# A change to a kernel

A Trainium2 kernel in Tile. Each change is traced through the code before it is run; then its result is given, and at the end why.

## The inputs

From the reference program:

~~~python
kernel_name = 'mk_flamingo_gated_d1_seqx_r4_4e5f4d'
~~~

The reference program's inputs, by name, type and shape:

~~~text
x: float32 [8, 256, 512]
ctx_2048: float32 [8, 256, 512]
mask_BxS2_bk0: bool [8, 256]
g_xattn: float32 [1]
g_ffn: float32 [1]
L0_ffn_w_router: float32 [8, 512]
L0_ffn_w_gate: float32 [8, 192, 512]
L0_ffn_w_up: float32 [8, 192, 512]
L0_ffn_w_down: float32 [8, 512, 192]
~~~

## The kernel

This version passes the check below.

~~~python
import math
from contextlib import ExitStack
import concourse.bass as bass
import concourse.tile as tile
from concourse import mybir
from concourse.masks import make_identity
from concourse._compat import with_exitstack
FP = mybir.dt.float32
I32 = mybir.dt.int32
U32 = mybir.dt.uint32
AF = mybir.ActivationFunctionType
ALU = mybir.AluOpType
AX = mybir.AxisListType
PSUM = bass.MemoryType.PSUM
DRAM = bass.MemoryType.DRAM
PE, DVE, ACT, POOL, SP = (getattr(mybir.EngineType, n) for n in ("PE", "DVE", "Activation", "Pool", "SP"))
P = 128
B, S, D, M = 8, 256, 512, 256
E, I = 8, 192
T = B * S
TT = S // P
NT = T // P
HC = D // P
MC = M // P
IH = I // 2
EJ = E + 1
NL = 2 * EJ
LT = T // P
NQ = NT + E - 1
Q2 = 32
NS = Q2 + NQ
CV = 64
NP = B // 2
N0 = NT + 3
EPS = 1e-5
SC = 1.0 / math.sqrt(D)
BIG = 1e30
@with_exitstack
def gated_xattn_moe(ctx: ExitStack, tc: tile.TileContext, x, xT, ctxn, ctxT, mask, maskT, g_x, g_f, wr, wgu, wd, out):
    nc = tc.nc
    const = ctx.enter_context(tc.tile_pool(name="const", bufs=1))
    wp = ctx.enter_context(tc.tile_pool(name="w", bufs=1))
    xp = ctx.enter_context(tc.tile_pool(name="x", bufs=NT))
    cp = ctx.enter_context(tc.tile_pool(name="ctx", bufs=3))
    wk = ctx.enter_context(tc.tile_pool(name="work", bufs=1))
    sm_ = ctx.enter_context(tc.tile_pool(name="small", bufs=4))
    rt = ctx.enter_context(tc.tile_pool(name="route", bufs=1))
    ps = ctx.enter_context(tc.tile_pool(name="ps", bufs=8, space=PSUM))
    dr = ctx.enter_context(tc.tile_pool(name="dr", bufs=1, space=DRAM))
    apart = []
    def make(pool, size, tag, bufs, shape, name):
        if not apart:
            return pool.tile(shape, FP, tag=tag, bufs=bufs, name=name)
        key = "bank" if tag == "ps" else name.split("_")[0]
        if key not in apart[0]:
            apart[0][key] = pool.tile([P, size], FP, tag=tag, bufs=bufs, name=name)
        n = math.prod(shape[1:])
        v = apart[0][key][0:shape[0], 0:n]
        return v if len(shape) == 2 else v.rearrange("p (a b) -> p a b", a=shape[1])
    def row(shape, name):
        return make(wk, 512, "row", 12, shape, name)
    def half(shape, name):
        return make(wk, 256, "half", 8, shape, name)
    def chunks(shape, name):
        return make(wk, 512, "xT", 4, shape, name)
    def bank(shape, name):
        return make(ps, 512, "ps", 8, shape, name)
    ident = const.tile([P, P], FP, name="ident")
    make_identity(nc, ident)
    ones = const.tile([P, P], FP, name="ones")
    nc.gpsimd.memset(ones, 1.0)
    halves = const.tile([P, 2], FP, name="halves")
    nc.gpsimd.memset(halves[:, 0:1], 0.5)
    nc.gpsimd.memset(halves[:, 1:2], -0.5)
    mhalf = halves[:, 1:2]
    warm = const.tile([P, 2], FP, name="warm")
    nc.scalar.activation(warm, halves, AF.Exp)
    slot = const.tile([P, CV], FP, name="slot")
    nc.gpsimd.iota(slot, pattern=[[1, CV]], base=0, channel_multiplier=0, allow_small_or_imprecise_dtypes=True)
    mval = const.tile([P, MC], FP, name="mval")
    nc.gpsimd.iota(mval, pattern=[[P, MC]], base=0, channel_multiplier=1, allow_small_or_imprecise_dtypes=True)
    mk0 = const.tile([P, B, MC], FP, name="mk0")
    nc.gpsimd.memset(mk0, 0.0)
    goff = const.tile([P, NP], FP, name="goff")
    for h in range(2):
        nc.gpsimd.iota(goff[h * CV:(h + 1) * CV, :], pattern=[[2 * M, NP]], base=h * M, channel_multiplier=0,
                       allow_small_or_imprecise_dtypes=True)
    below = const.tile([P, P], FP, name="below")
    nc.gpsimd.affine_select(out=below, in_=ones, pattern=[[1, P]], compare_op=ALU.is_gt, fill=0.0,
                            base=0, channel_multiplier=-1)
    rest = const.tile([P, P], FP, name="rest")
    nc.gpsimd.affine_select(out=rest, in_=ones, pattern=[[-1, P]], compare_op=ALU.is_ge, fill=0.0,
                            base=0, channel_multiplier=1)
    ecol = const.tile([P, 2, EJ], FP, name="ecol")
    nc.gpsimd.iota(ecol, pattern=[[0, 2], [1, EJ]], base=0, channel_multiplier=0, allow_small_or_imprecise_dtypes=True)
    lbase = const.tile([1, NL], FP, name="lbase")
    nc.gpsimd.iota(lbase, pattern=[[T, NL]], base=0, channel_multiplier=0, allow_small_or_imprecise_dtypes=True)
    ltile = const.tile([P, NL], FP, name="ltile")
    nc.gpsimd.iota(ltile, pattern=[[-LT, NL]], base=0, channel_multiplier=0, allow_small_or_imprecise_dtypes=True)
    nc.gpsimd.tensor_scalar(ltile[:, E:EJ], ltile[:, E:EJ], float(Q2), None, ALU.add)
    keep = const.tile([P, NL], FP, name="keep")
    nc.gpsimd.memset(keep, 1.0)
    nc.gpsimd.memset(keep[:, E:EJ], 0.0)
    qv = const.tile([P, 1], FP, name="qv")
    nc.gpsimd.iota(qv, pattern=[[0, 1]], base=0, channel_multiplier=1, allow_small_or_imprecise_dtypes=True)
    iw = const.tile([P, NT, 2, 4], FP, name="iw")
    nc.gpsimd.memset(iw, 0.0)
    nc.gpsimd.iota(iw[:, :, :, 0], pattern=[[P, NT], [0, 2]], base=0, channel_multiplier=1,
                   allow_small_or_imprecise_dtypes=True)
    none = const.tile([P, NL * LT, 4], FP, name="none")
    nc.gpsimd.memset(none, 0.0)
    nc.gpsimd.memset(none[:, :, 0:1], float(T))
    prs = [[const.tile([P, 2, CV], FP, name=f"pr_{h}_{t}") for t in range(TT)] for h in range(2)]
    for h in range(2):
        for t in range(TT):
            nc.gpsimd.memset(prs[h][t], 0.0)
    mk8 = const.tile([P, B, MC], maskT.dtype, name="mk8")
    nc.sync.dma_start(out=mk8, in_=maskT)
    xs = [xp.tile([P, D], FP, tag="xt", name=f"x_{i}") for i in range(NT)]
    xTs = []
    def load_batch(b):
        t = cp.tile([P, HC, S], FP, tag="xT", bufs=3, name=f"xT_{b}")
        nc.sync.dma_start(out=t, in_=xT[b])
        xTs.append(t)
        for i in range(b * TT, (b + 1) * TT):
            nc.sync.dma_start(out=xs[i], in_=x[i * P:(i + 1) * P, :])
    load_batch(0)
    gates = const.tile([P, 2], FP, name="gates")
    nc.sync.dma_start(out=gates[:, 0:1], in_=g_x.unsqueeze(0).broadcast_to([P, 1]))
    nc.sync.dma_start(out=gates[:, 1:2], in_=g_f.unsqueeze(0).broadcast_to([P, 1]))
    tg = const.tile([P, 2], FP, name="tg")
    hg = const.tile([P, 1], FP, name="hg")
    wr_sb = wp.tile([P, HC, E], FP, name="wr_sb")
    nc.sync.dma_start(out=wr_sb, in_=wr)
    load_batch(1)
    load_batch(2)
    GU, DN = HC * 2 * I, 2 * D
    wgu_sb = wp.tile([P, E * GU], FP, name="wgu_sb")
    wd_sb = wp.tile([IH, E * DN], FP, name="wd_sb")
    def load_expert(e):
        nc.sync.dma_start(out=wgu_sb[:, e * GU:(e + 1) * GU], in_=wgu[:, e * GU:(e + 1) * GU])
        nc.sync.dma_start(out=wd_sb[:, e * DN:(e + 1) * DN], in_=wd[:, e * DN:(e + 1) * DN])
    xn_d = dr.tile([T + 1, D], FP, name="xn_d")
    acc_d = dr.tile([T + 1, D], FP, name="acc_d")
    list_d = dr.tile([NL * T, 4], FP, name="list_d")
    mx = rt.tile([P, NT, 8], FP, name="mx")
    ix = rt.tile([P, NT, 8], U32, name="ix")
    rank = bank([P, NL], "rank")
    KEEP = {}
    spacer = const.tile([1, 1], FP, name="spacer")
    def stats(src, nm):
        st = sm_.tile([P, 6], FP, tag="st", name=f"st_{nm}")
        nc.vector.bn_stats(st, src)
        mv = sm_.tile([P, 2], FP, tag="mv", name=f"mv_{nm}")
        nc.vector.bn_aggr(mv, st)
        return mv
    def turned(src, nm):
        pt = bank([P, HC, P], f"pt_{nm}")
        for c in range(HC):
            nc.tensor.transpose(pt[:, c, :], src[:, c * P:(c + 1) * P], ident)
        dst = chunks([P, HC, P], f"xT_{nm}")
        nc.scalar.copy(dst, pt)
        return dst
    cnt = rt.tile([P, B], FP, name="cnt")
    vgt = rt.tile([P, B], FP, name="vgt")
    many = rt.tile([1, 1], I32, name="many")
    gid = rt.tile([P, NP], U32, name="gid")
    cns = [cp.tile([P, D], FP, name=f"cn_{p}", tag="cn", bufs=NP) for p in range(NP)]
    cTs = {}
    def m_find():
        mkf = rt.tile([P, B, MC], FP, name="mkf")
        nc.vector.tensor_copy(mkf, mk8)
        nc.vector.tensor_copy(mk0[:, :, 1], mkf[:, :, 0])
        pos = rt.tile([P, B, MC], FP, name="mpos")
        nc.vector.tensor_scalar(pos, mkf, -1000.0, 1000.0, ALU.mult, ALU.add)
        pm = bank([P, 2, B, MC], "pm")
        nc.tensor.matmul(pm[:, 0], lhsT=below, rhs=mkf, start=True, stop=False)
        nc.tensor.matmul(pm[:, 0], lhsT=ones, rhs=mk0, start=False, stop=True)
        nc.tensor.matmul(pm[:, 1], lhsT=ones, rhs=mkf, start=True, stop=True)
        nc.vector.tensor_tensor(pos, pos, pm[:, 0], ALU.add)
        pidx = bank([P, NP], "pidx")
        posv = pos.rearrange("p (n h) c -> p n c h", h=2)
        for p in range(NP):
            oh = sm_.tile([P, MC, 2, CV], FP, tag="oh", bufs=2, name=f"oh_{p}")
            nc.vector.tensor_tensor(oh, slot.unsqueeze(1).unsqueeze(1).broadcast_to([P, MC, 2, CV]),
                                    posv[:, p].unsqueeze(3).broadcast_to([P, MC, 2, CV]), ALU.is_equal)
            for c in range(MC):
                nc.tensor.matmul(pidx[:, p:p + 1], lhsT=oh[:, c].rearrange("p h v -> p (h v)"), rhs=mval[:, c:c + 1],
                                 start=(c == 0), stop=(c == MC - 1))
            nc.vector.tensor_tensor(gid[:, p:p + 1], pidx[:, p:p + 1], goff[:, p:p + 1], ALU.add)
            nc.gpsimd.indirect_dma_start(out=cns[p], out_offset=None, in_=ctxn.rearrange("b m d -> (b m) d"),
                                         in_offset=bass.IndirectOffsetOnAxis(ap=gid[:, p:p + 1], axis=0))
        nc.vector.tensor_reduce(cnt, pm[:, 1], AX.X, ALU.add)
        most = rt.tile([P, 1], FP, name="most")
        nc.vector.tensor_reduce(most, cnt, AX.X, ALU.max)
        nc.vector.tensor_copy(many, most[0:1, :])
        nc.vector.tensor_scalar(most, most, float(CV), None, ALU.is_le)
        nc.vector.tensor_scalar(vgt, cnt, 1.0, most, ALU.min, ALU.mult)
        nc.scalar.activation(tg, gates, AF.Tanh)
        nc.vector.tensor_scalar(hg, tg[:, 1:2], 0.5, None, ALU.mult)
        nc.vector.tensor_scalar(vgt, vgt, tg[:, 0:1], None, ALU.mult)
    def m_turn(p):
        mv = stats(cns[p], f"c{p}")
        nc.vector.tensor_scalar(mv[:, 0:1], mv[:, 0:1], -1.0, None, ALU.mult)
        g = row([P, D], f"cc_{p}")
        nc.scalar.activation(g, cns[p], AF.Identity, bias=mv[:, 0:1])
        pt = bank([P, HC, P], f"pt_c{p}")
        for c in range(HC):
            nc.tensor.transpose(pt[:, c, :], g[:, c * P:(c + 1) * P], ident)
        cTs[p] = cp.tile([P, HC, 2, CV], FP, name=f"cT_{p}", tag="cT", bufs=2)
        nc.scalar.copy(cTs[p].rearrange("p c h v -> p c (h v)"), pt)
    def m_hide(b):
        neg = sm_.tile([P, CV], FP, tag="neg", bufs=2, name=f"neg_{b}")
        nc.vector.tensor_scalar(neg, slot, cnt[:, b:b + 1], -BIG, ALU.is_ge, ALU.mult)
        KEEP["neg", b] = neg
    def long_way():
        cT = wgu_sb[:, 0:HC * M].rearrange("p (c m) -> p c m", c=HC)
        cn = wgu_sb[:, HC * M:HC * M + MC * D].rearrange("p (c d) -> p c d", c=MC)
        mk = rt.tile([P, M], mask.dtype, name="mk")
        one = {k: rt.tile([P, n], FP, name=k) for k, n in
               (("l_st", 6), ("l_mv", 2), ("l_rs", 1), ("l_vg", 1), ("l_nmx", 1), ("l_den", 1))}
        mv, rs, vg, nmx, den = (one[k] for k in ("l_mv", "l_rs", "l_vg", "l_nmx", "l_den"))
        for b in range(B):
            nc.gpsimd.dma_start(out=mk, in_=mask[b:b + 1, :].broadcast_to([P, M]))
            nc.gpsimd.dma_start(out=cT, in_=ctxT[b])
            nc.gpsimd.dma_start(out=cn, in_=ctxn[b].rearrange("(c p) d -> p c d", p=P))
            neg = half([P, M], "ln")
            nc.vector.tensor_scalar(neg, mk, -1.0, BIG, ALU.add, ALU.mult)
            nc.vector.tensor_reduce(vg, mk, AX.X, ALU.max)
            nc.vector.tensor_mul(vg, vg, tg[:, 0:1])
            for i in range(b * TT, (b + 1) * TT):
                nc.vector.bn_stats(one["l_st"], xs[i])
                nc.vector.bn_aggr(mv, one["l_st"])
                nc.vector.tensor_scalar(mv[:, 1:2], mv[:, 1:2], EPS, None, ALU.add)
                nc.gpsimd.tensor_tensor(rs, mv[:, 1:2], mhalf, ALU.pow)
                xa = row([P, D], "lx")
                nc.vector.tensor_scalar(xa, xs[i], mv[:, 0:1], rs, ALU.subtract, ALU.mult)
                xaT = turned(xa, "l")
                psc = bank([P, M], "psc_l")
                for c in range(HC):
                    nc.tensor.matmul(psc, lhsT=xaT[:, c, :], rhs=cT[:, c, :], start=(c == 0), stop=(c == HC - 1))
                sc = half([P, M], "ls")
                nc.vector.tensor_tensor_reduce(sc, psc, neg, -SC, BIG, ALU.add, ALU.min, nmx)
                pr = half([P, M], "lp")
                nc.scalar.activation(pr, sc, AF.Exp, bias=nmx, scale=-1.0, accum_out=den)
                nc.vector.reciprocal(den, den)
                nc.vector.tensor_mul(den, den, vg)
                ppt = bank([P, MC, P], "ppt_l")
                for c in range(MC):
                    nc.tensor.transpose(ppt[:, c, :], pr[:, c * P:(c + 1) * P], ident)
                prT = half([P, MC, P], "lt")
                nc.scalar.copy(prT, ppt)
                pav = bank([P, D], "pav_l")
                for c in range(MC):
                    nc.tensor.matmul(pav, lhsT=prT[:, c, :], rhs=cn[:, c, :], start=(c == 0), stop=(c == MC - 1))
                nc.vector.scalar_tensor_tensor(xs[i], pav, den, xs[i], ALU.mult, ALU.add)
    def a_stats(i):
        mv = stats(xs[i], f"a{i}")
        nc.vector.tensor_scalar(mv[:, 1:2], mv[:, 1:2], EPS, None, ALU.add)
        rs = sm_.tile([P, 1], FP, tag="rs", name=f"rs_{i}")
        nc.gpsimd.tensor_tensor(rs, mv[:, 1:2], mhalf, ALU.pow)
        KEEP["rs", i] = rs
    def a_scores(i):
        b, t = divmod(i, TT)
        p, h = divmod(b, 2)
        psc = bank([P, CV], f"psc_{i}")
        for c in range(HC):
            nc.tensor.matmul(psc, lhsT=xTs[b][:, c, t * P:(t + 1) * P], rhs=cTs[p][:, c, h, :],
                             start=(c == 0), stop=(c == HC - 1))
        sc = sm_.tile([P, CV], FP, tag="sc", bufs=2, name=f"sc_{i}")
        top = sm_.tile([P, 1], FP, tag="top", name=f"top_{i}")
        nc.vector.tensor_tensor_reduce(sc, psc, KEEP["neg", b], SC, -BIG, ALU.add, ALU.max, top)
        rs = KEEP.pop(("rs", i))
        nc.vector.scalar_tensor_tensor(top, top, -1.0, rs, ALU.mult, ALU.mult)
        den = sm_.tile([P, 1], FP, tag="den", name=f"den_{i}")
        nc.scalar.activation(prs[h][t][:, h, :], sc, AF.Exp, bias=top, scale=rs, accum_out=den)
        KEEP["den", i] = den
    def a_probs(i):
        b, t = divmod(i, TT)
        ppt = bank([P, P], f"ppt_{i}")
        nc.tensor.transpose(ppt, prs[b % 2][t].rearrange("p h v -> p (h v)"), ident)
        prT = half([P, P], f"prT_{i}")
        nc.scalar.copy(prT, ppt)
        r, den = sm_.tile([P, 1], FP, tag="r", name=f"r_{i}"), KEEP.pop(("den", i))
        nc.vector.reciprocal(r, den)
        nc.vector.tensor_mul(r, r, vgt[:, b:b + 1])
        KEEP["prT", i], KEEP["r", i] = prT, r
    def a_values(i):
        pav = bank([P, D], f"pav_{i}")
        nc.tensor.matmul(pav, lhsT=KEEP.pop(("prT", i)), rhs=cns[i // TT // 2], start=True, stop=True)
        total = sm_.tile([P, 1], FP, tag="total", name=f"total_{i}")
        nc.vector.scalar_tensor_tensor(xs[i], pav, KEEP.pop(("r", i)), xs[i], ALU.mult, ALU.add, accum_out=total)
        nm = iw[:, i, 0, 2:3]
        nc.vector.tensor_scalar(nm, total, -1.0 / D, None, ALU.mult)
        square = row([P, D], f"sq_{i}")
        ve = sm_.tile([P, 1], FP, tag="ve", name=f"ve_{i}")
        nc.scalar.activation(square, xs[i], AF.Square, bias=nm, accum_out=ve)
        KEEP["ve", i] = ve
    def f_scale(i):
        ve = KEEP.pop(("ve", i))
        nc.vector.tensor_scalar(ve, ve, 1.0 / D, EPS, ALU.mult, ALU.add)
        nc.gpsimd.tensor_tensor(iw[:, i, :, 3], ve.broadcast_to([P, 2]), halves, ALU.pow)
    def f_norm(i):
        rs = iw[:, i, 1, 3:4]
        nb = sm_.tile([P, 1], FP, tag="nb", name=f"nb_{i}")
        nc.vector.tensor_mul(nb, iw[:, i, 0, 2:3], rs)
        y = row([P, D], f"xf_{i}")
        nc.scalar.activation(y, xs[i], AF.Identity, bias=nb, scale=rs)
        nc.sync.dma_start(out=xn_d[i * P:(i + 1) * P, :], in_=y)
        KEEP["xf", i] = y
    def f_turn(i):
        KEEP["xfT", i] = turned(KEEP.pop(("xf", i)), f"f{i}")
    def f_logits(i):
        xT = KEEP.pop(("xfT", i))
        plg = bank([P, E], f"plg_{i}")
        for c in range(HC):
            nc.tensor.matmul(plg, lhsT=xT[:, c, :], rhs=wr_sb[:, c, :], start=(c == 0), stop=(c == HC - 1))
        KEEP["plg", i] = plg
    def f_choose(i):
        plg = KEEP.pop(("plg", i))
        nc.vector.max(mx[:, i, :], plg)
        nc.vector.max_index(ix[:, i, :], mx[:, i, :], plg)
        m = sm_.tile([P, 2, EJ], FP, tag="m", name=f"m_{i}")
        nc.vector.tensor_tensor(m, ecol, ix[:, i, 0:2].unsqueeze(2).broadcast_to([P, 2, EJ]), ALU.is_equal)
        KEEP["m", i] = m
        if i % TT == TT - 1:
            weights(i - TT + 1, i + 1)
    def weights(lo, hi):
        n = hi - lo
        d = sm_.tile([P, n], FP, tag="d", name=f"d_{lo}")
        nc.vector.tensor_sub(d, mx[:, lo:hi, 1], mx[:, lo:hi, 0])
        nc.scalar.activation(d, d, AF.Exp)
        o = sm_.tile([P, n], FP, tag="o", name=f"o_{lo}")
        nc.vector.tensor_scalar(o, d, 1.0, None, ALU.add)
        nc.vector.reciprocal(o, o)
        nc.vector.tensor_scalar(iw[:, lo:hi, 0, 1], o, hg, None, ALU.mult)
        nc.vector.tensor_mul(iw[:, lo:hi, 1, 1], d, iw[:, lo:hi, 0, 1])
    def f_rank(i):
        m = KEEP["m", i].rearrange("p k e -> p (k e)")
        nc.tensor.matmul(rank, lhsT=below, rhs=m, start=False, stop=True, skip_group_check=True)
        at = sm_.tile([P, 2, EJ], FP, tag="at", name=f"at_{i}")
        nc.vector.tensor_mul(at, KEEP["m", i], rank.rearrange("p (k e) -> p k e", k=2))
        pos = sm_.tile([P, 2], U32, tag="pos", name=f"pos_{i}")
        with nc.allow_low_precision(reason="whole numbers under 2 ** 16"):
            nc.vector.tensor_reduce(pos, at, AX.X, ALU.add)
        nc.tensor.matmul(rank, lhsT=rest, rhs=KEEP.pop(("m", i)).rearrange("p k e -> p (k e)"), start=False, stop=True, skip_group_check=True)
        KEEP["pos", i] = pos
    def f_list(i):
        pos = KEEP.pop(("pos", i))
        for k in range(2):
            free(nc.gpsimd.indirect_dma_start(
                out=list_d[:, :], out_offset=bass.IndirectOffsetOnAxis(ap=pos[:, k:k + 1], axis=0),
                in_=iw[:, i, k, :], in_offset=None), "list")
    def free(inst, group):
        nc.gpsimd.memset(spacer, 0.0)
        inst = inst.ins
        tc.declare_no_dep(inst, group=group, reason="other rows")
        tc.add_to_no_dep_group(group, inst)
    def on(f, i):
        if 0 <= i < NT:
            f(i)
    with tc.manual_schedule(engines={PE, DVE, ACT, POOL, SP}):
        m_find()
        a_stats(0)
        m_turn(0)
        v = nc.values_load(many[0:1, 0:1], engines=[PE, DVE, ACT, POOL, SP], min_val=0, max_val=M,
                           skip_runtime_bounds_check_because="rows of a memory")
        with tc.If(v > CV):
            apart.append({})
            long_way()
        apart.clear()
        nc.gpsimd.dma_start(out=list_d.rearrange("(p r) c -> p r c", p=P), in_=none)
        for d in (xn_d, acc_d):
            nc.gpsimd.dma_start(out=d[T:T + 1, :], in_=none[0:1].rearrange("p r c -> p (r c)")[:, 0:D])
        nc.tensor.matmul(rank, lhsT=ones[0:1, :], rhs=lbase, start=True, stop=True)
        m_hide(0)
        a_stats(1)
        for s in range(NT + 6):
            on(f_scale, s - 2)
            on(f_choose, s - 5)
            on(a_scores, s)
            on(a_probs, s - 1)
            on(f_rank, s - 5)
            on(f_norm, s - 2)
            on(a_values, s - 1)
            on(f_turn, s - 3)
            on(f_logits, s - 4)
            if (s - 5) % TT == TT - 1:
                for k in range(TT):
                    on(f_list, s - 5 - TT + 1 + k)
            on(a_stats, s + 2)
            if s % TT == TT - 1 and s + 1 < NT:
                m_hide((s + 1) // TT)
            if s % 4 == 2 and s // 4 + 1 < NP:
                m_turn(s // 4 + 1)
            if s % TT == 1 and s // TT + 3 < B:
                load_batch(s // TT + 3)
            if 2 <= s < 2 + E:
                load_expert(s - 2)
        u = rt.tile([P, NL], I32, name="u")
        nc.vector.tensor_scalar(u, rank, float(P - 1), None, ALU.add)
        nc.vector.tensor_scalar(u, u, 7, None, ALU.arith_shift_right)
        nti = rt.tile([P, NL], FP, name="nti")
        nc.vector.tensor_tensor(nti, u, ltile, ALU.add)
        end = rt.tile([P, NL], FP, name="end")
        nc.vector.tensor_tensor_scan(end, keep, nti, 0.0, ALU.mult, ALU.add)
        past = rt.tile([P, NL - 1], FP, name="past")
        nc.vector.tensor_scalar(past, end[:, 0:NL - 1], qv, None, ALU.is_le)
        j = rt.tile([P, 1], FP, name="j")
        nc.vector.tensor_reduce(j, past, AX.X, ALU.add)
        begin = rt.tile([P, 1], FP, name="begin")
        nc.vector.tensor_tensor_reduce(past, past, end[:, 0:NL - 1], 1.0, 0.0, ALU.mult, ALU.max, begin)
        at = rt.tile([P, 1], FP, name="at")
        nc.vector.tensor_scalar(at, j, float(LT), qv, ALU.mult, ALU.add)
        src = rt.tile([P, 1], U32, name="src")
        nc.vector.tensor_sub(src, at, begin)
        lists = rt.tile([NS, P, 4], FP, name="lists")
        nc.gpsimd.indirect_dma_start(out=lists.rearrange("q r c -> q (r c)"), out_offset=None,
                                     in_=list_d.rearrange("(q r) c -> q (r c)", r=P),
                                     in_offset=bass.IndirectOffsetOnAxis(ap=src[0:NS, :], axis=0))
        pj = bank([1, NS], "pj")
        nc.tensor.transpose(pj, j[0:NS, :], ident[0:NS, 0:NS])
        eqi = rt.tile([1, NS], I32, name="eqi")
        nc.vector.tensor_scalar(eqi[:, 0:Q2], pj[:, 0:Q2], float(E - 1), None, ALU.min)
        nc.vector.tensor_scalar(eqi[:, Q2:NS], pj[:, Q2:NS], float(EJ), float(E - 1), ALU.subtract, ALU.min)
        nt_i = rt.tile([1, 2], I32, name="nt_i")
        nc.vector.tensor_copy(nt_i[:, 0:1], end[0:1, E - 1:E])
        nc.vector.tensor_scalar(nt_i[:, 1:2], end[0:1, NL - 1:NL], float(Q2), None, ALU.subtract)
        pid = bank([P, 4, NS], "pid")
        for c in range(4):
            nc.tensor.transpose(pid[:, c, :], lists[:, :, c], ident[0:NS, 0:NS])
        ids = rt.tile([P, NS], U32, name="ids")
        nc.vector.tensor_copy(ids, pid[:, 0, :])
        wq = rt.tile([P, NS], FP, name="wq")
        nc.vector.tensor_copy(wq, pid[:, 1, :])
        mq = rt.tile([P, NQ], FP, name="mq")
        nc.vector.tensor_scalar(mq, pid[:, 2, 0:NQ], -1.0, None, ALU.mult)
        dq = rt.tile([P, NQ], FP, name="dq")
        nc.vector.tensor_copy(dq, pid[:, 3, 0:NQ])
    def gather(src, q, name):
        g = row([P, D], f"{name}_{q}")
        nc.gpsimd.indirect_dma_start(out=g, out_offset=None, in_=src[:, :],
                                     in_offset=bass.IndirectOffsetOnAxis(ap=ids[:, q:q + 1], axis=0))
        KEEP[name, q] = g
    def scatter(dst, q, z, group):
        free(nc.gpsimd.indirect_dma_start(out=dst, out_offset=bass.IndirectOffsetOnAxis(ap=ids[:, q:q + 1], axis=0),
                                          in_=z, in_offset=None, bounds_check=T - 1, oob_is_err=False), group)
    def turn(q):
        KEEP["xgT", q] = turned(KEEP["xg", q], f"g{q}")
    def gate_up(q):
        v = nc.values_load(eqi[0:1, q:q + 1], engines=[PE], min_val=0, max_val=E - 1,
                           skip_runtime_bounds_check_because="a count of comparisons, at most E - 1")
        KEEP["v", q] = v
        xgT = KEEP.pop(("xgT", q))
        pgu = bank([P, 2 * I], f"pgu_{q}")
        for c in range(HC):
            nc.tensor.matmul(pgu, lhsT=xgT[:, c, :], rhs=wgu_sb[:, bass.ds(v * GU + c * 2 * I, 2 * I)],
                             start=(c == 0), stop=(c == HC - 1))
        th = half([P, I], f"th_{q}")
        nc.scalar.activation(th, pgu[:, 0:I], AF.Tanh, scale=0.5)
        nc.vector.scalar_tensor_tensor(th, th, 1.0, pgu[:, 0:I], ALU.add, ALU.mult)
        h = half([P, I], f"h_{q}")
        nc.vector.tensor_mul(h, th, pgu[:, I:2 * I])
        KEEP["h", q] = h
    def flip(q):
        h = KEEP.pop(("h", q))
        pht = bank([IH, 2, P], f"pht_{q}")
        for k in range(2):
            nc.tensor.transpose(pht[:, k, :], h[:, k * IH:(k + 1) * IH], ident)
        hT = half([IH, 2, P], f"hT_{q}")
        nc.vector.tensor_copy(hT, pht)
        KEEP["hT", q] = hT
    def down(q):
        hT, v = KEEP.pop(("hT", q)), KEEP.pop(("v", q))
        py = bank([P, D], f"py_{q}")
        for k in range(2):
            nc.tensor.matmul(py, lhsT=hT[:, k, :], rhs=wd_sb[:, bass.ds(v * DN + k * D, D)],
                             start=(k == 0), stop=(k == 1))
        y, xg = row([P, D], f"y_{q}"), KEEP.pop(("xg", q))
        if q < Q2:
            nc.scalar.activation(y, py, AF.Identity, bias=mq[:, q:q + 1], scale=wq[:, q:q + 1])
            nc.vector.scalar_tensor_tensor(y, xg, dq[:, q:q + 1], y, ALU.mult, ALU.add)
            scatter(acc_d[:, :], q, y, "acc")
        else:
            nc.scalar.activation(y, py, AF.Copy, scale=wq[:, q:q + 1])
            KEEP["y", q] = y
    def add(q):
        y, a = KEEP.pop(("y", q)), KEEP.pop(("acc", q))
        nc.vector.tensor_add(y, y, a)
        scatter(out, q, y, "out")
    AHEAD, LAG = 4, 4
    def run(qs, side=None, after=None):
        n = len(qs)
        def at(f, s, *more):
            if 0 <= s < n:
                f(*more[:1], qs[s], *more[1:]) if more else f(qs[s])
        for s in range(min(AHEAD, n)):
            at(gather, s, xn_d, "xg")
        for s in range(min(2, n)):
            at(turn, s)
        for s in range(n + LAG):
            at(gather, s + AHEAD, xn_d, "xg")
            at(gate_up, s)
            at(flip, s - 1)
            at(turn, s + 2)
            at(down, s - 2)
            if side and s >= 2 and s - 2 < n and qs[s - 2] == after:
                side()
            if 0 <= s - 3 < n and qs[s - 3] >= Q2:
                at(gather, s - 3, acc_d, "acc")
            if 0 <= s - LAG < n and qs[s - LAG] >= Q2:
                at(add, s - LAG)
    def more_tiles(k):
        if N0 < NQ:
            v = nc.values_load(nt_i[0:1, k:k + 1], engines=[PE, DVE, ACT, POOL, SP], min_val=0, max_val=NQ,
                               skip_runtime_bounds_check_because="tiles that the lists fill")
            with tc.If(v > N0):
                apart.append({})
                for q in range(k * Q2 + N0, k * Q2 + NQ):
                    gather(xn_d, q, "xg")
                    if k:
                        gather(acc_d, q, "acc")
                    turn(q)
                    gate_up(q)
                    flip(q)
                    down(q)
                    if k:
                        add(q)
                apart.clear()
    with tc.manual_schedule(engines={PE, DVE, ACT, POOL, SP}):
        run([*range(N0), *range(Q2, Q2 + N0)], lambda: more_tiles(0), N0 - 1)
        more_tiles(1)
def kernel(x, ctx_2048, mask_BxS2_bk0, g_xattn, g_ffn, L0_ffn_w_router, L0_ffn_w_gate, L0_ffn_w_up, L0_ffn_w_down):
    import numpy as np
    import concourse.bacc as bacc
    from concourse.bass_utils import run_bass_kernel_spmd
    x, ctxn, mask, g_x, g_f, wr, wg, wu, wd = (np.asarray(a) for a in (
        x, ctx_2048, mask_BxS2_bk0, g_xattn, g_ffn, L0_ffn_w_router, L0_ffn_w_gate, L0_ffn_w_up, L0_ffn_w_down))
    c = np.ascontiguousarray
    wgu = np.concatenate([wg, wu], axis=1)
    arrays = {
        "x": c(x.reshape(T, D)),
        "xT": c(x.reshape(B, S, HC, P).transpose(0, 3, 2, 1)),
        "ctxn": c(ctxn),
        "ctxT": c(ctxn.reshape(B, M, HC, P).transpose(0, 3, 2, 1)),
        "mask": c(mask),
        "maskT": c(mask.reshape(B, MC, P).transpose(2, 0, 1)),
        "g_x": c(g_x),
        "g_f": c(g_f),
        "wr": c(wr.reshape(E, HC, P).transpose(2, 1, 0)),
        "wgu": c(wgu.reshape(E, 2 * I, HC, P).transpose(3, 0, 2, 1).reshape(P, E * HC * 2 * I)),
        "wd": c(wd.reshape(E, D, 2, IH).transpose(3, 0, 2, 1).reshape(IH, E * 2 * D)),
    }
    nc = bacc.Bacc("TRN2", target_bir_lowering=False, num_devices=1)
    args = [nc.dram_tensor(k, a.shape, mybir.dt.from_np(a.dtype), kind="ExternalInput").ap() for k, a in arrays.items()]
    args.append(nc.dram_tensor("out", (T, D), FP, kind="ExternalOutput").ap())
    with tile.TileContext(nc) as tc:
        gated_xattn_moe(tc, *args)
    r = run_bass_kernel_spmd(nc, [arrays], core_ids=[0])
    return r.results[0]["out"].reshape(B, S, D)
~~~

## The check

Each version is built for the chip and then run in the instruction-level simulator with its race detector on. The run must end, and the outputs must be finite and agree with the reference within bounds. A version can fail by a data race, a semaphore race, a deadlock, NaN or inf, wrong values, a read of memory that it has not written, or a refusal by the build. The simulator fills memory that was never written with NaN and refuses most reads of bytes that still belong to an earlier tile. Tile gives a tile its slot at its first write; tiles of one tag take their slots in the order in which the code first writes them, while other ready work may be reordered; a deadlock over slots is found when the kernel is built.

## Change 1, to the kernel above

~~~diff
--- before.py
+++ after.py
@@ -31,7 +31,7 @@
 NS = Q2 + NQ
 CV = 64
 NP = B // 2
-N0 = NT + 3
+N0 = NT + 1
 EPS = 1e-5
 SC = 1.0 / math.sqrt(D)
 BIG = 1e30
@@ -194,7 +194,7 @@
         most = rt.tile([P, 1], FP, name="most")
         nc.vector.tensor_reduce(most, cnt, AX.X, ALU.max)
         nc.vector.tensor_copy(many, most[0:1, :])
-        nc.vector.tensor_scalar(most, most, float(CV), None, ALU.is_le)
+        nc.vector.tensor_scalar(most, most, 20.0, None, ALU.is_le)
         nc.vector.tensor_scalar(vgt, cnt, 1.0, most, ALU.min, ALU.mult)
         nc.scalar.activation(tg, gates, AF.Tanh)
         nc.vector.tensor_scalar(hg, tg[:, 1:2], 0.5, None, ALU.mult)
@@ -365,7 +365,7 @@
         m_turn(0)
         v = nc.values_load(many[0:1, 0:1], engines=[PE, DVE, ACT, POOL, SP], min_val=0, max_val=M,
                            skip_runtime_bounds_check_because="rows of a memory")
-        with tc.If(v > CV):
+        with tc.If(v > 20):
             apart.append({})
             long_way()
         apart.clear()
~~~

### Trace

1. Hunks in order.
   - `N0 = NT + 1`: 19 becomes 17. It touches the `run` queue list, `after`, and the range and condition in `more_tiles`; NQ = 16 + 8 - 1 = 23 and Q2 = 32 stay.
   - `most` is compared with 20.0 instead of 64.0; it feeds `vgt`.
   - `tc.If(v > 20)` replaces `v > CV`; it guards `long_way`. CV stays 64, so `slot`, `prs` and `cTs` keep their shapes.

2. N0, main run. The queue list is 0..16 then 32..48, 34 entries. `side` fires at `qs[s-2] == 16`, so s = 18. `down(16)` has just run, and the first `gather(..., acc_d)` for q = 32 (index 17) comes at s = 20. Therefore the scatters of extra tiles 17..22 precede every acc gather. The order holds.

3. N0, side branch. At s = 18 live rows are xg for indices 17..22 and y for index 16. Does the single `row` bank inside the If starve? Rows held number about 6 of 12, and each `apart` key (xg, y, acc) takes one, giving 9. Half tiles held are few against 8, with th, h and hT adding three. PSUM: `rank` and `pm`-style banks are past, and one shared key "bank" is used. Inside the branch, `gate_up` reloads v from `eqi[q]` for q in 17..22 and 49..54, within NS = 55. The ranges fit.

4. N0, coverage. k = 0 covers 17..22, k = 1 covers 49..54. If the tile count is 17 or less, the skipped tiles are empty. Values stay whole whichever branch runs.

5. Thresholds agree with each other? `many` holds the largest count as I32; `most` becomes 1 for max <= 20, and the branch is taken for max > 20. Exactly one path contributes: vgt is 0 on the long path, so the compact `pav` is multiplied by 0. A count of 21..64 gives finite compact scores, so 0 times finite is harmless.

6. Is the branch taken? `setup_inputs` is not printed. The capacity of 64 out of M = 256 rows was enough or the long path was already working in the passing run; a largest count between 21 and 64 over eight batches is plausible, and then this change opens `long_way` for the first time.

7. `long_way`, memory operands. `mk`, `cT`, `cn` are loaded by gpsimd DMAs inside the loop. `cT` occupies wgu_sb columns 0..1023 and `cn` 1024..2047, and `load_expert` comes at s >= 2, after the If. `tg` is written in `m_find`. These reads are supplied.

8. `long_way`, xs. It runs `for b in range(B)` and `nc.vector.bn_stats(one["l_st"], xs[i])` for i = 0..15. Who fills xs before this? `load_batch(0)`, `(1)`, `(2)` fill xs[0..5]. The other loads stand in the later loop: `if s % TT == 1 and s // TT + 3 < B: load_batch(s // TT + 3)`. At s = 1 it is batch 3 (xs[6], xs[7]), at s = 3 batch 4, at s = 9 batch 7 (xs[14], xs[15]).

9. By hand: b = 0 reads xs[0], xs[1], loaded. b = 2 reads xs[4], xs[5], loaded. b = 3 reads xs[6], whose only preceding writer would be `load_batch(3)`, located after the If. The pool has bufs=NT = 16, one slot for each tile, so these bytes were never written and hold NaN. bn_stats gives NaN mean and variance, then `rs`, `xa`, the scores and `xs[6]` itself are NaN.

10. Does anything hide it? The later load rewrites xs[6..15] with plain x, which wipes NaN from the final stream but also discards the long-path attention of batches 3..7, while vgt = 0 adds none. So even without a stop on NaN along the way the outputs are wrong. The same code sat in the passing version, consistent with a branch not entered there.

11. `long_way` PSUM: the If body uses one shared bank beside `rank`, `pm`, `pidx` and `pt_c0`; nothing new arises from the diff.

12. Weighing. The N0 hunk closes by the ordering at s = 18 versus s = 20. The threshold hunks fail if any batch has more than 20 valid rows: first met is NaN read out of xs[6] in `bn_stats`, ahead of wrong final values from the overwritten residual. A count never above 20 would let it pass. The forecast is NaN on the way, with unwritten read as its cause.

Verdict before the run: it produces NaN or inf (chance of passing: 22 in 100).

### Result

The version read memory that it had not written, or went out of bounds.

~~~text
RuntimeError: Attempt to read data for sbuf tensor x_6_140 (id: 34) accessed memory that's uninitialized
~~~

## Trying a fix

Steps 8 and 9 found it: `x_6` in the message is `xs[6]`, read by `bn_stats` at b = 3. This repair loads tiles 6 to 15 before the If and, as step 10 requires, never reloads them afterwards.

~~~diff
--- before.py
+++ after.py
@@ -123,5 +123,5 @@
         nc.sync.dma_start(out=t, in_=xT[b])
         xTs.append(t)
-        for i in range(b * TT, (b + 1) * TT):
+        for i in range(b * TT, (b + 1) * TT if b < 3 else b * TT):
             nc.sync.dma_start(out=xs[i], in_=x[i * P:(i + 1) * P, :])
     load_batch(0)
@@ -135,4 +135,6 @@
     load_batch(1)
     load_batch(2)
+    for i in range(3 * TT, NT):
+        nc.sync.dma_start(out=xs[i], in_=x[i * P:(i + 1) * P, :])
     GU, DN = HC * 2 * I, 2 * D
     wgu_sb = wp.tile([P, E * GU], FP, name="wgu_sb")
~~~

All 16 `xs` tiles are filled before the branch, each once, and the later `load_batch` calls fetch only `xT`, so the long path's residual survives. The pool already holds NT slots, so no space is added. The risk is a second fault in `long_way`, whose later batches have not yet run, or in `more_tiles`, which N0 = 17 may open. Its score signs, shared bank and zeroed `vgt` read as consistent, which favours a pass. Chance of passing: 83 in 100.

The patched version passed the check.

The pass confirms that loading `xs[6]` to `xs[15]` once, before the branch, removes the refusal and keeps the long path's residual; the patched version was not run on a chip. The patch cures the fault and keeps all three hunks. It gives up issuing the last ten x loads between steps of the main loop. The run does not show whether `more_tiles` opened its branch, so `N0 = NT + 1` is not proven alone.

## Why change 1 failed

The rule is the stated check: a read of unwritten memory by an instruction such as `bn_stats` is refused. The lines also stand in the passing kernel, where the guard `v > CV` kept the branch shut, since an open branch would have made the same read. `tc.If(v > 20)` opened it, so the largest count exceeds 20 and is at most 64.

On a chip (not run) the code implies harm: stale bytes are read for batches 3 to 7, then the late loads restore plain x, while `vgt` is 0. Their attention term is lost wherever the gate is nonzero.

The trace in hindsight. The trace found the cause, but the stated outcome was wrong: the verdict put NaN first. Steps 8 and 9 decided it by finding no earlier writer for `xs[6]`. Step 12's "first met is NaN read out of xs[6]" is false, and so is step 9's "bn_stats gives NaN mean and variance": the simulator refuses the read itself, before a NaN value can spread. Step 6's alternative "the long path was already working in the passing run" is ruled out: with the same late loads, that path would have raised this refusal. Step 11's "beside `rank`" is false: its first write, the `lbase` matmul, follows the If. Step 3 lets each of xg, y and acc take a row, but at k = 0 no acc is gathered; its 9 comes out only because "about 6" leaves out the y of index 16 that it lists (six xg and one y held, plus two). Step 5's "Exactly one path contributes" does not hold for batches 3 to 7 once the branch is open: as step 10 says, the late loads discard the long path's term and `vgt` = 0 adds none. Step 6 guessed at unprinted inputs; the message settles that the branch was taken.

To carry over. When a changed threshold can open a rarely taken branch, list every tile the branch reads over its full loop range and find for each a write that precedes the read, before the branch or inside it, and check that no later load overwrites a result of the branch that is still needed.
